# A change to a kernel

A Trainium2 kernel in raw Bass. Each change is traced through the code before it is run; then its result is given, and at the end why.

## The inputs

The reference program's inputs, by name, type and shape:

~~~text
x: float32 [8, 512, 256]
ctx_1024: float32 [8, 1601, 256]
L0_attn_past_kv: float32 [16, 16, 16]
L0_attn_W_qkv: float32 [256, 768]
L0_attn_gn_weight: float32 [16]
L0_attn_gn_bias: float32 [16]
L0_xattn_Wq: float32 [256, 256]
L0_xattn_bq: float32 [256]
L0_xattn_Wk: float32 [256, 256]
L0_xattn_bk: float32 [256]
L0_xattn_Wv: float32 [256, 256]
L0_xattn_bv: float32 [256]
L0_xattn_Wo: float32 [256, 256]
L0_xattn_bo: float32 [256]
L0_ffn_gate_w: float32 [8, 256]
L0_ffn_lb_bias: float32 [8]
L0_ffn_expert_gate_w: float32 [8, 128, 256]
L0_ffn_expert_up_w: float32 [8, 128, 256]
L0_ffn_expert_down_w: float32 [8, 256, 128]
L0_ffn_shared_gate_w: float32 [256, 256]
L0_ffn_shared_up_w: float32 [256, 256]
L0_ffn_shared_down_w: float32 [256, 256]
~~~

## The kernel

This version passes the check below. Parts that the changes do not touch are left out, as marked.

~~~python
from contextlib import ExitStack
import numpy as np
import concourse.bass as bass
from concourse import mybir
F32 = mybir.dt.float32
BF16 = mybir.dt.bfloat16
F32R = mybir.dt.float32r
ALU = mybir.AluOpType
ACT = mybir.ActivationFunctionType
AX = mybir.AxisListType
P = 128
B, T, D, H = 8, 512, 256, 16
HD = D // H
TT = T // P
KT = D // P
HT = P // HD
NT = B * TT
S = 1601
SC = -(-S // P)
EPS = 1e-5
def widths(total, step):
    return [min(step, total - i) for i in range(0, total, step)]
R_BANKS = 6
SPLIT_PASSES = ((1, 0), (0, 1), (0, 0))
Y_BANKS = (7, 6)
HPAIR = 2
R_BY_ACT = ("q", "k", "out")
def r_items(b):
    def score(c):
        return [("score", b, c, i) for i in range(TT)]
    def state(c):
        return [("state", b, c, f) for f in range(KT)]
# ... lines 33 to 46 stand in the diff
    with ExitStack() as ctx:
        def sb(name, shape, dt=F32):
            return ctx.enter_context(nc.sbuf_tensor(name, shape, dt))
        def sem(name):
            return ctx.enter_context(nc.semaphore(name))
        ps = ctx.enter_context(nc.psum_tensor("r_ps", [P, 8, 512], F32))
        ident = sb("r_ident", [P, P])
        decay = sb("r_decay", [P, H, P])
        qdecay = sb("r_qdecay", [P, KT, P])
        kscale = sb("r_kscale", [P, D])
# ... lines 57 to 62 left out
        past = sb("r_past", [P, KT, HD])
# ... lines 64 to 66 left out
        xn = sb("r_xn", [P, TT, D])
        xnT = [sb(f"r_xnT{part}", [P, KT, T], F32R) for part in ("_rounded", "_rest")]
# ... lines 69 to 72 left out
        kd = sb("r_kd", [P, TT, D])
        vz = sb("r_vz", [P, TT, H // 2, 4, HD])
        probs = sb("r_probs", [P, 2, H, P])
        state = sb("r_state", [P, TT, KT, P])
        stmp = sb("r_stmp", [P, KT, P])
        rT = sb("r_rT", [P, TT, KT, P])
        bst = sb("r_bst", [P, TT, 6])
        lmv = sb("r_lmv", [P, TT, 2])
        rbst = sb("r_rbst", [P, TT, 6])
# ... lines 82 to 87 stand in the diff
        std = sb("r_std", [P, TT])
        rstd = sb("r_rstd", [P, TT])
        ga = sb("r_ga", [P, KT])
        gbm = sb("r_gbm", [P, KT])
        y = sb("r_y", [P, KT, T])
        x_loaded, consts = sem("x_loaded"), sem("r_consts")
        filled, drained_v, drained_a = sem("r_filled"), sem("r_drained_v"), sem("r_drained_a")
# ... lines 95 to 100 stand in the diff
        x1_ready, vz_zero = sem("x1_ready"), sem("vz_zero")
        ident_loaded = sem("ident_loaded")
        rw_loaded, rw_rounded, rw_split = sem("rw_loaded"), sem("rw_rounded"), sem("rw_split")
        link_r = sem("r_link")
        NCONST = 10
        def wait_drained(engine, item):
            n = R_AT[item]
            engine.wait_ge(drained_a if item[0] in R_BY_ACT else drained_v, R_NTH[n])
        def read(engine, *item):
            engine.wait_ge(filled, R_AT[item] + 1)
            return ps[:, R_AT[item] % R_BANKS, :]
        block = ctx.enter_context(nc.Block())
        @block.sync
        def _(sp):
            sp.dma_start(x_all[:, 0:TT, :], io["x"][0].rearrange("(n p) d -> p n d", p=P)).then_inc(x_loaded, 16)
            sp.dma_start(ident[:], io["ident"]).then_inc(ident_loaded, 16)
            sp.dma_start(wqkv[:], io["wqkv"].rearrange("(k p) n -> p k n", p=P)).then_inc(rw_loaded, 16)
            for t, name in ((kscale, "kscale"), (qdecay, "qdecay"), (headmask, "headmask"),
# ... lines 119 to 121 left out
            for b in range(1, B):
                sp.wait_ge(x_loaded, 16 * b)
                sp.dma_start(x_all[:, b * TT:(b + 1) * TT, :],
                             io["x"][b].rearrange("(n p) d -> p n d", p=P)).then_inc(x_loaded, 16)
            cross_inputs.load(sp, io)
        @block.tensor
        def _(pe):
            def v_of(c, f):
                return vz[:, c, f * HT // 2:(f + 1) * HT // 2, 0:4:3, :]
# ... lines 131 to 137 stand in the diff
                if b:
                    pe.wait_ge(x1_ready, b * 2)
                for half in range(2):
                    for t in range(2):
                        for f in range(KT):
                            m = pe.transpose(ps[:, Y_BANKS[half], t * D + f * P:t * D + (f + 1) * P],
                                             y[:, f, (2 * half + t) * P:(2 * half + t + 1) * P], ident[:])
                    m.then_inc(y_filled, 1)
            def stats(b):
                pe.wait_ge(stats_ready, b + 1)
                pe.matmul(ps[:, R_BANKS, 0:2], meanw[:], rs2[:], start=True, stop=True).then_inc(stats_filled, 1)
            def turn_rows(b):
                pe.wait_ge(xn_ready, b + 1)
                for f in range(KT):
                    o = bank("xnT", b, f)
                    for t in range(TT):
                        m = pe.transpose(ps[:, o, t * P:(t + 1) * P], xn[:, t, f * P:(f + 1) * P], ident[:])
# ... lines 155 to 161 left out
            def project(kind, b):
                wait_drained(pe, ("xnT", b, KT - 1))
                part = 0 if kind == "q" else 1
                for f in range(KT):
                    product(ps[:, bank(kind, b, f), :],
                            lambda l, kk: w_parts[l][:, kk, part * D + f * P:part * D + (f + 1) * P],
                            lambda r, kk: xnT[r][:, kk, :]).then_inc(filled, 1)
            def values(b, c):
                o = bank("v", b, c)
                product(ps[:, o, D:2 * D], lambda l, kk: xnT[l][:, kk, c * P:(c + 1) * P],
# ... lines 172 to 177 left out
            def scores(b, c):
                banks = [bank("score", b, c, i) for i in range(TT)]
                for f in range(KT):
                    if c == 0:
                        pe.wait_ge(q_wide, b * KT * HPAIR + (f + 1) * HPAIR)
                    for i, o in enumerate(banks):
                        rows = slice(32 * i, 32 * (i + 1))
                        m = pe.matmul(ps[:, o, f * HPAIR * P:(f + 1) * HPAIR * P], kT[b % 2][rows, f, c * P:(c + 1) * P],
                                      qwide[b % 2][rows, f, :, c * P:(c + 1) * P], start=True, stop=True)
                        if f == KT - 1:
                            m.then_inc(filled, 1)
# ... lines 189 to 194 stand in the diff
            def output(b, c):
                wait_drained(pe, ("state", b, c - 1, KT - 1) if c else ("score", b, 0, TT - 1))
                if c == 1:
                    pe.wait_ge(q_decayed, b + 1)
                o = bank("out", b, c)
                for f in range(KT):
                    pe.matmul(ps[:, o, f * P:(f + 1) * P], past_bd[:, f, :], qT[b % 2][:, f, c * P:(c + 1) * P],
                              start=f == 0, stop=False, skip_group_check=True)
                    if c:
                        pe.matmul(ps[:, o, f * P:(f + 1) * P], state[:, c, f, :], qg[:, f, c * P:(c + 1) * P],
                                  start=False, stop=False, skip_group_check=True)
                for f in range(KT):
                    for odd in range(2):
                        for pair in range(HT // 2):
                            h = f * HT + 2 * pair + odd
                            m = pe.matmul(ps[32 * pair:32 * (pair + 1), o, f * P:(f + 1) * P],
                                          vz[:, c, h // 2, 2 * odd:2 * odd + 2, :].rearrange("p x d -> p (x d)"),
                                          probs[:, c % 2, h, :], start=False,
                                          stop=f == KT - 1 and odd == 1 and pair == HT // 2 - 1,
                                          tile_position=(0, 32 * pair), skip_group_check=True)
                m.then_inc(filled, 1)
            def batch(b):
                for c in range(TT):
                    values(b, c)
# ... lines 219 to 227 stand in the diff
                    turn_y(b - 1)
                scores(b, 2)
                if b < B - 1:
                    project("q", b + 1)
                states(b, 1)
                output(b, 1)
                scores(b, 3)
# ... lines 235 to 246 left out
            for b in range(B):
                batch(b)
            stats(B - 1)
            turn_y(B - 1)
        @block.scalar
        def _(act):
            def root(kind, b):
                act.wait_ge(var_ready, root_no(kind, b))
                nc.scalar.activation(std[:], var[:], ACT.Sqrt).then_inc(std_ready, 1)
            def widen(b, f):
                wait_drained(act, ("q", b, f))
# ... lines 258 to 263 stand in the diff
            def keep_q(b):
                for f in range(KT):
                    nc.scalar.activation(qT[b % 2][:, f, :], read(act, "q", b, f), ACT.Copy).then_inc(drained_a, 1)
                    widen(b, f)
            def keep_k(b):
                for f in range(KT):
                    nc.scalar.activation(kT[b % 2][:, f, :], read(act, "k", b, f), ACT.Copy).then_inc(drained_a, 1)
            def keep_out(b, c):
                nc.scalar.activation(rT[:, c].rearrange("p f t -> p (f t)"), read(act, "out", b, c)[:, 0:D],
# ... lines 273 to 281 stand in the diff
                    act.wait_ge(y_ready, b * KT)
                keep_out(b, 0)
                if b < B - 1:
                    keep_q(b + 1)
                if b:
                    root("second", b - 1)
                keep_out(b, 1)
# ... lines 289 to 302 stand in the diff
            root("second", B - 1)
        @block.gpsimd
        def _(pool):
            nc.gpsimd.memset(vz[:], 0.0).then_inc(vz_zero, 1)
            cross_inputs.preset(nc.gpsimd)
            pool.wait_ge(rw_rounded, 1)
            nc.gpsimd.tensor_tensor(w_parts[1][:], wqkv[:], w_parts[0][:], ALU.subtract).then_inc(rw_split, 1)
            pool.wait_ge(consts, 16 * NCONST)
            def decay_q(b):
# ... lines 312 to 315 left out
                nc.gpsimd.tensor_tensor(qg[:].rearrange("p k (c t) -> p k c t", c=TT),
                                        qT[b % 2][:].rearrange("p k (c t) -> p k c t", c=TT), qd,
                                        ALU.mult).then_inc(q_decayed, 1)
            def group_norm(b):
                pool.wait_ge(affine_ready, b + 1)
                nc.gpsimd.tensor_tensor(pool_carrier[:], ga[:], gbm[:], ALU.add)
                for f in range(KT):
                    nc.gpsimd.tensor_scalar(y[:, f, :].rearrange("p (c t) -> p c t", c=TT), rT[:, :, f, :], ga[:, f:f + 1], gbm[:, f:f + 1],
                                            ALU.mult, ALU.add).then_inc(y_ready, 1)
# ... lines 325 to 330 left out
        def _(dve):
            steps = [0]
            def link(ins):
                steps[0] += 1
                ins.then_inc(link_r, 1)
                dve.wait_ge(link_r, steps[0])
            def carry_wait():
                nc.vector.memset(carrier[:], 0.0)
            def row_moments(b):
                for t in range(TT):
                    ins = nc.vector.bn_stats(bst[:, t, :], x_all[:, b * TT + t, :])
                link(ins)
                carry_wait()
                for t in range(TT):
                    ins = nc.vector.bn_aggr(lmv[:, t, :], bst[:, t, :])
                link(ins)
# ... lines 347 to 360 stand in the diff
                    xb = x_all[:, b * TT + 2 * half:b * TT + 2 * half + 2, :]
                    nc.vector.tensor_tensor(xb, xb, ps[:, Y_BANKS[half], :].rearrange("p (t d) -> p t d", t=2),
                                            ALU.add).then_inc(x1_ready, 1)
                dve.wait_ge(x1_ready, b * 2 + 2)
                carry_wait()
                row_moments(b)
            def keep_second(b):
                out = ln2[:, b * TT:(b + 1) * TT, :]
                nc.vector.tensor_copy(out[:, :, 0], lmv[:, :, 0])
                dve.wait_ge(std_ready, root_no("second", b))
                link(nc.vector.reciprocal(out[:, :, 1], std[:]))
            def batch_moments(b):
                dve.wait_ge(chunk_stats, (b + 1) * TT)
                carry_wait()
                link(nc.vector.bn_aggr(rmv[:], rbst[:]))
                nc.vector.tensor_copy(rs2[:, 0:1], rmv[:, 0:1])
                nc.vector.scalar_tensor_tensor(out=rs2[:, 1:2], in0=rmv[:, 0:1], scalar=rmv[:, 0:1],
                                               in1=rmv[:, 1:2], op0=ALU.mult, op1=ALU.add).then_inc(stats_ready, 1)
            def batch_variance(b):
                dve.wait_ge(stats_filled, b + 1)
                link(nc.vector.tensor_copy(gs2[:], ps[:, R_BANKS, 0:2]))
                link(nc.vector.tensor_scalar(rmv[:, 0:1], gs2[:, 0:1], gs2[:, 0:1], None, ALU.mult))
                link(nc.vector.tensor_scalar(rmv[:, 1:2], gs2[:, 1:2], rmv[:, 0:1], EPS, ALU.subtract, ALU.add))
                nc.vector.tensor_copy(var[:], rmv[:, 1:2].broadcast_to([P, TT])).then_inc(var_ready, 1)
            def batch_affine(b):
                dve.wait_ge(std_ready, root_no("batch", b))
                link(nc.vector.reciprocal(rstd[:], std[:]))
                link(nc.vector.tensor_scalar(ga[:], gw[:], rstd[:, 0:1], None, ALU.mult))
                link(nc.vector.tensor_scalar(gbm[:], ga[:], gs2[:, 0:1], None, ALU.mult))
                nc.vector.tensor_tensor(gbm[:], gb[:], gbm[:], ALU.subtract).then_inc(affine_ready, 1)
            def keep_xnT(b):
                for f in range(KT):
                    o = read(dve, "xnT", b, f)
                    dve.wait_ge(rounded, b * KT + f + 1)
# ... lines 395 to 403 stand in the diff
                for i in range(TT):
                    o = read(dve, "score", b, c, i)
                    nc.vector.tensor_tensor(heads(probs[:, c % 2], i), o.rearrange("p (f t) -> p f t", f=KT),
                                            heads(decay, i), ALU.mult).then_inc(drained_v, 1)
            def states(b, c):
                for f in range(KT):
                    o = read(dve, "state", b, c, f)
                    if c == 0:
                        nc.vector.tensor_tensor(state[:, 1, f, :], o[:, 0:P], blockmask[:], ALU.mult).then_inc(drained_v, 1)
                    else:
                        wait_drained(dve, ("state", b, c - 1, f))
                        link(nc.vector.tensor_tensor(stmp[:, f, :], o[:, 0:P], blockmask[:], ALU.mult))
                        nc.vector.scalar_tensor_tensor(out=state[:, c + 1, f, :], in0=state[:, c, f, :],
                                                       scalar=chunkdecay[:, f:f + 1], in1=stmp[:, f, :],
                                                       op0=ALU.mult, op1=ALU.add).then_inc(drained_v, 1)
            def output(b, c):
                wait_drained(dve, ("out", b, c))
                nc.vector.bn_stats(rbst[:, c, :], rT[:, c].rearrange("p f t -> p (f t)")).then_inc(chunk_stats, 1)
# ... lines 422 to 433 stand in the diff
                values(b, 3)
# ... lines 435 to 443 stand in the diff
                if b:
                    second_moments(b - 1)
                states(b, 1)
                output(b, 1)
                if b:
# ... lines 449 to 458 stand in the diff
            mask_h = blockmask[:].rearrange("p (h e) -> p h e", h=HT).unsqueeze(1).broadcast_to([P, KT, HT, HD])
            for f in range(KT):
                ins = nc.vector.scalar_tensor_tensor(out=past_bd[:, f, :].rearrange("p (h e) -> p h e", h=HT),
# ... lines 462 to 468 stand in the diff
            batch_variance(B - 1)
            batch_affine(B - 1)
            second_moments(B - 1)
            keep_second(B - 1)
G = 4
GH = H // G
# ... lines 475 to 477 left out
XR = NB * HD
# ... lines 479 to 481 left out
FULL = S // 512
# ... lines 483 to 489 left out
NQ, NK = len(Q_COLS), len(K_COLS)
# ... lines 491 to 495 left out
BY_ACT = ("xnT", "q", "k", "v", "shift", "oT")
# ... lines 497 to 508 left out
def pieces_of(prev, following):
# ... lines 510 to 514 left out
    if prev:
        spread(0, (NORM_CHUNK, 4, 5, 7, 8), [("norm", G - 1), ("oT", 0), ("oT", 1), ("wo", 0), ("wo", 1)])
    for g in range(1, G):
        at[g][NORM_CHUNK].append(("norm", g - 1))
# ... lines 519 to 521 left out
    if following:
        q, k, v = q_pieces(), [k_pieces(f) for f in range(KT)], v_pieces()
        spread(0, (6, 9, 11, 12), [v[0], ("xnT", 0), ("xnT", 1), q[0]])
# ... lines 525 to 528 left out
def work_of(prev, following):
    first = [[[] for _ in range(SC)] for _ in range(G)]
    second = [[[] for _ in range(SC)] for _ in range(G)]
    early = 2 * 2 * AHEAD
    for g in range(G):
        if g < G - 1 or following:
# ... lines 535 to 537 left out
            for c in range(SC - AHEAD):
                n = 2 * -(-len(todo) // (2 * (SC - AHEAD - c)))
                first[g][c] += todo[0:2]
                second[g][c] += todo[2:n]
                todo = todo[n:]
            assert not todo
        if g < G - 2 or following:
            todo = maxima_items((g + 2) % G)[:early]
            for c in range(SC - AHEAD, SC):
                first[g][c] += todo[0:2]
                second[g][c] += todo[2:4]
                todo = todo[4:]
    pieces = pieces_of(prev, following)
    return [[(first[g][c], pieces[g][c], second[g][c]) for c in range(SC)] for g in range(G)]
def order(plan):
    return [item for group in plan for chunk in group for part in chunk for item in part]
def prologue_items():
    out = k_pieces(0) + [("xnT", f) for f in range(KT)] + q_pieces() + v_pieces()
# ... lines 556 to 562 left out
PLANS = [work_of(b > 0, b < B - 1) for b in range(B)]
PROLOGUE = prologue_items()
END = [("norm", G - 1), ("oT", 0), ("oT", 1), ("wo", 0), ("wo", 1)]
# ... lines 566 to 577 left out
def split_no(b, kind, f, i):
    if b == 0:
        ahead = {"q": NK + f * NQ, "k": f * (NK + KT * NQ)}
    else:
        ahead = {"q": f * NQ, "k": KT * NQ + f * NK}
    return b * SPLITS + ahead[kind] + i
class Stats:
    def __init__(self, nc, ctx):
        self.bst = ctx.enter_context(nc.sbuf_tensor("f_bst", [P, NT, 6], F32))
        self.mv = ctx.enter_context(nc.sbuf_tensor("f_mv", [P, NT, 2], F32))
        self.rows = (B - 1) * TT
class CrossInputs:
    def __init__(self, nc, ctx):
        def sb(name, shape):
            return ctx.enter_context(nc.sbuf_tensor(name, shape, F32))
        def sem(name):
            return ctx.enter_context(nc.semaphore(name))
# ... lines 595 to 599 left out
        self.vst = [sb(f"x_vst{g}", [P, SC, GH, HD + 1]) for g in range(G)]
# ... lines 601 to 619 left out
def cross_attention(nc, x_all, ln2, io, given, stats):
    with ExitStack() as ctx:
        def sb(name, shape, dt=F32):
            return ctx.enter_context(nc.sbuf_tensor(name, shape, dt))
        def sem(name):
            return ctx.enter_context(nc.semaphore(name))
# ... lines 626 to 642 left out
        xn, xnT = o_all, oT
# ... lines 644 to 651 left out
        filled, drained_v, drained_a = sem("w_filled"), sem("w_drained_v"), sem("w_drained_a")
        s_filled, exp_done, pv_used = sem("s_filled"), sem("exp_done"), sem("pv_used")
        pv_evac = sem("pv_evac")
        xn_ready, m_loaded = sem("x_xn_ready"), sem("m_loaded")
# ... lines 656 to 663 left out
        def split(engine, ops, dst, n, count, w):
            engine.wait_ge(drained_a, count)
            whole = rest[:, n % WHOLE, 0:w]
            ops.tensor_tensor(dst(0), whole, zero[:].broadcast_to([P, w]), ALU.add).then_inc(split_step, 1)
            engine.wait_ge(split_step, n + 1)
            ops.tensor_tensor(dst(1), whole, dst(0), ALU.subtract).then_inc(split_done, 1)
# ... lines 670 to 684 left out
        def _(sp):
# ... lines 686 to 692 left out
            def load_group(b, g, which="qk"):
                f, lo = g // 2, (g % 2) * GH * HD
# ... lines 695 to 699 left out
                for name, dst, src, parts in (("q", qst[g], q_dram, QPARTS), ("k", kst[g], k_dram, KPARTS)):
                    for half in range(2 if name in which else 0):
                        for n, part in enumerate(parts):
                            at = half * ROWS + n * HD
                            rows = src[b, f, part, lo:lo + GH * HD, :].rearrange("(j h d) c -> h d j c", h=2, d=HD)
                            sp.dma_start(dst[at:at + HD, :, :].bitcast(F32), rows[half]).then_inc(kq_loaded[g], 16)
# ... lines 706 to 750 left out
        def _(pe):
# ... lines 752 to 756 left out
            def fill(b, n, g=0):
                item = STREAM[n]
                kind = item[0]
                if n >= W_BANKS:
                    pe.wait_ge(drained_a if STREAM[n - W_BANKS][0] in BY_ACT else drained_v, NTH[n - W_BANKS])
                o = ps[:, WORK + n % W_BANKS, :]
                if kind == "xnT":
                    pe.wait_ge(xn_ready, b + 2)
                    for t in range(TT):
                        m = pe.transpose(o[:, t * P:(t + 1) * P], xn[:, t, item[1] * P:(item[1] + 1) * P], ident[:])
                elif kind == "q":
                    _, f, i = item
                    pe.wait_ge(drained_a, done(b, ("xnT", 1)))
                    c, w = Q_COLS[i]
                    for kk in range(KT):
                        m = pe.matmul(o[:, 0:w], wq[:, kk, f * P:(f + 1) * P], xnT[:, kk, c:c + w],
# ... lines 773 to 803 left out
                elif kind == "shift":
                    pe.wait_ge(drained_v, done(b, ("tails", item[1], PAIRS - 1, 1)))
# ... lines 806 to 809 left out
                elif kind == "norm":
# ... lines 811 to 813 left out
                elif kind == "oT":
                    pe.wait_ge(drained_v, done(b, ("norm", G - 1)))
# ... lines 816 to 826 left out
            def values(b, g, q):
# ... lines 828 to 836 left out
                for j in range(GH):
                    slot = (GH * x + issued(j)) % (2 * GH)
                    m = pe.matmul(ps[32 * j:32 * j + HD + 1, PV, :], vst[g][0:w, q, j, :],
# ... lines 840 to 843 left out
            def scores(b, g, c, pair):
                w = min(P, S - c * P)
                for h in (1, 0):
                    n = GH * (b * CHUNKS + g * SC + c) + issued(2 * pair + h)
                    if n >= S_BANKS:
                        pe.wait_ge(exp_done, n - S_BANKS + 1)
                    rows = slice(h * ROWS, h * ROWS + XR + MR)
                    pe.matmul(ps[0:w, n % S_BANKS, :], kst[g][rows, pair, c * P:c * P + w],
                              qst[g][rows, pair, :], start=True, stop=True).then_inc(s_filled, 1)
            def woven(b, g, c, pair, n, some):
                ahead = len(some) - 1 if some and all(item[0] == "max" for item in some) else 0
                for i in range(ahead):
                    fill(b, n + i, g)
                scores(b, g, c, pair)
                for i in range(ahead, len(some)):
# ... lines 859 to 864 left out
            for b in range(B):
                for g in range(G):
                    pe.wait_ge(m_loaded, MLOADS * (b * G + g + 1))
                    for c in range(SC):
                        first, pieces, second = PLANS[b][g][c]
# ... lines 870 to 872 left out
                        n = woven(b, g, c, 1, n + len(pieces), second)
# ... lines 874 to 882 left out
        def _(act):
            def drain(b, n, g=0):
# ... lines 885 to 893 left out
                elif kind == "v":
# ... lines 895 to 899 left out
                    nc.scalar.activation(v_all[0:w, c, :], o[0:w, 0:D], ACT.Copy).then_inc(drained_a, 1)
                elif kind == "xnT":
                    if b > 0:
                        act.wait_ge(drained_v, done(b, ("wo", 1)))
                    act.wait_ge(filled, n + 1)
                    nc.scalar.activation(xnT[:, item[1], :], o, ACT.Copy).then_inc(drained_a, 1)
                elif kind == "oT":
                    act.wait_ge(filled, n + 1)
                    nc.scalar.activation(oT[:, item[1], :], o, ACT.Copy).then_inc(drained_a, 1)
                elif kind == "shift":
# ... lines 910 to 912 left out
                    nc.scalar.activation(mrows[:], o[0:GH * MR, :], ACT.Copy).then_inc(drained_a, 1)
            def keep_whole(o, bias, i, w, n):
# ... lines 915 to 917 left out
                nc.scalar.activation(rest[:, i % WHOLE, 0:w], o[:, 0:w], ACT.Identity, bias=bias).then_inc(drained_a, 1)
            def evacuate(group):
                act.wait_ge(pv_used, group * SC)
                nc.scalar.activation(ou[:], ps[:, PV, :], ACT.Copy).then_inc(pv_evac, 1)
# ... lines 922 to 926 left out
            for b in range(B):
                for g in range(G):
                    for c in range(SC):
                        w = min(P, S - c * P)
                        for pair in range(2):
                            x = b * CHUNKS + g * SC + c
                            for s in range(GH * x + 2 * pair, GH * x + 2 * pair + 2):
# ... lines 934 to 936 left out
                                nc.scalar.activation(probs[0:w, s % (2 * GH), :], ps[0:w, s % S_BANKS, :],
                                                     ACT.Exp, scale=HD ** -0.5).then_inc(exp_done, 1)
                            if c == 1 and pair == 0 and (b or g):
                                if b and g == 0:
                                    act.wait_ge(drained_v, done(b - 1, ("norm", G - 2)))
                                elif b and g == 1:
                                    act.wait_ge(drained_v, done(b, ("norm", G - 1)))
                                elif g >= 2:
                                    act.wait_ge(drained_v, done(b, ("norm", g - 2)))
# ... lines 946 to 950 left out
            act.wait_ge(drained_v, done(B - 1, ("norm", G - 2)))
# ... lines 952 to 956 left out
        def _(pool):
            def place_v(g):
                for rows, lo, hi in ((P, 0, SC - 1), (S - (SC - 1) * P, SC - 1, SC)):
                    cols = slice(g * GH * HD, (g + 1) * GH * HD)
                    nc.gpsimd.tensor_tensor(
                        vst[g][0:rows, lo:hi, :, 0:HD],
                        v_all[0:rows, lo:hi, cols].rearrange("p c (j d) -> p c j d", d=HD),
                        bv[0:rows, cols].rearrange("p (j d) -> p j d", d=HD).unsqueeze(1).broadcast_to(
                            [rows, hi - lo, GH, HD]), ALU.add).then_inc(v_ready, 1)
            def add_bias(b):
                pool.wait_ge(xn_ready, b + 1)
                xb = x_all[:, b * TT:(b + 1) * TT, :]
                nc.gpsimd.tensor_tensor(xb, xb, bo[:].unsqueeze(1).broadcast_to([P, TT, D]), ALU.add).then_inc(biased, 1)
# ... lines 970 to 995 left out
        def _(dve):
            steps = [0]
            def link(ins):
                steps[0] += 1
                ins.then_inc(link_x, 1)
                dve.wait_ge(link_x, steps[0])
            def normalise(b):
                for t in range(TT):
                    row = b * TT + t
                    ins = nc.vector.tensor_scalar(xn[:, t, :], x_all[:, row, :], ln2[:, row, 0:1], ln2[:, row, 1:2],
                                                  ALU.subtract, ALU.mult)
                ins.then_inc(xn_ready, 1)
            def drain(b, n, g=0):
# ... lines 1009 to 1012 left out
                if kind == "max":
                    _, _, pair, half, t, i = item
                    nc.vector.tensor_reduce(out=mx[:, 2 * pair + half, t, i:i + 1], in_=o, axis=AX.X,
                                            op=ALU.max).then_inc(drained_v, 1)
                elif kind == "tails":
                    _, _, pair, half = item
                    ins = nc.vector.tensor_reduce(out=mx[:, 2 * pair + half, :, FULL],
# ... lines 1020 to 1023 left out
                    else:
                        ins.then_inc(drained_v, 1)
                elif kind == "norm":
                    lo = item[1] * GH * HD
                    if item[1] == 0 and b < B - 1:
                        dve.wait_ge(drained_a, done(b, ("xnT", 1)))
                    o4 = o.rearrange("p (t j e) -> p t j e", t=TT, j=GH)
                    link(nc.vector.reciprocal(rden[:], o4[:, :, :, HD]))
                    nc.vector.tensor_tensor(
                        o_all[:, :, lo:lo + GH * HD].rearrange("p t (j d) -> p t j d", d=HD),
                        o4[:, :, :, 0:HD], rden[:].unsqueeze(3).broadcast_to([P, TT, GH, HD]),
                        ALU.mult).then_inc(drained_v, 1)
                elif kind == "wo":
# ... lines 1037 to 1039 left out
                    nc.vector.tensor_tensor(xb, xb, o.rearrange("p (n d) -> p n d", n=2), ALU.add).then_inc(drained_v, 1)
            def shift_of(last, o, b, g):
# ... lines 1042 to 1048 left out
                nc.vector.tensor_tensor(mparts[:, :, :, 1], negm, mparts[:, :, :, 0],
                                        ALU.subtract).then_inc(drained_v, 1)
            def attended_moments():
                dve.wait_ge(drained_v, done(B - 1, ("wo", 1)))
                for t in range(stats.rows):
                    ins = nc.vector.bn_stats(stats.bst[:, t, :], x_all[:, t, :])
# ... lines 1055 to 1070 left out
            for b in range(B):
                for g in range(G):
                    for c in range(SC):
                        if g == 0 and c == 7 and b < B - 1:
                            dve.wait_ge(drained_a, done(b, ("oT", 1)) if b else done(LEADER, ("xnT", 1)))
# ... lines 1076 to 1084 left out
E = 8
# ... lines 1086 to 1091 left out
HTILES = NT // HALVES
# ... lines 1093 to 1108 left out
def feed_forward(nc, x_all, stats, io, out, rows):
    with ExitStack() as ctx:
        def sb(name, shape, dt=F32):
            return ctx.enter_context(nc.sbuf_tensor(name, shape, dt))
        def sem(name):
            return ctx.enter_context(nc.semaphore(name))
# ... lines 1115 to 1132 left out
        std = sb("f_std", [P, NT])
        rstd = sb("f_rstd", [P, NT])
        shift = sb("f_shift", [P, NT])
        xn = sb("f_xn", [P, NT, D])
        xnT = sb("f_xnT", [P, KT, NT * P])
        logitsT = sb("f_logitsT", [P, T])
        logits = sb("f_logits", [P, NT, E])
        score = sb("f_score", [P, NT, E])
# ... lines 1141 to 1143 left out
        second = sb("f_second", [P, NT, E])
# ... lines 1145 to 1178 left out
        var_ready, std_ready, xn_ready = sem("f_var"), sem("f_std_ready"), sem("f_xn_ready")
# ... lines 1180 to 1211 left out
        def wait_rows(engine, n):
            if n in BY_SCALAR:
                engine.wait_ge(xn_scaled, (BY_SCALAR.index(n) + 1) * TT)
            else:
                engine.wait_ge(xn_ready, by_vector.index(n) + 1)
        block = ctx.enter_context(nc.Block())
        @block.sync
        def _(sp):
# ... lines 1220 to 1230 left out
            for n in range(NG):
                h, i = divmod(n, HG)
                wait_rows(sp, n)
                sp.dma_start(rows.x[h][i * T:(i + 1) * T, :].rearrange("(t p) d -> p t d", p=P),
                             xn[:, n * TT:(n + 1) * TT, :]).then_inc(xn_stored[h], 16)
# ... lines 1236 to 1242 left out
            for n in range(NG):
                sp.wait_ge(down_drained, 2 * (n + 1))
                sp.wait_ge(added, TOPK * TT * (n + 1))
                sp.dma_start(out[n].rearrange("(t p) d -> p t d", p=P), x_all[:, n * TT:(n + 1) * TT, :]).then_inc(stored, 16)
# ... lines 1247 to 1403 left out
        def _(act):
            def root(n):
                act.wait_ge(var_ready, n + 1)
                nc.scalar.activation(std[:, ROOTS[n]], mv[:, ROOTS[n], 1], ACT.Sqrt).then_inc(std_ready, 1)
            def scale_rows(n):
                act.wait_ge(shift_ready, 1)
                for t in range(n * TT, (n + 1) * TT):
                    nc.scalar.activation(xn[:, t, :], x_all[:, t, :], ACT.Identity, bias=shift[:, t:t + 1],
                                         scale=rstd[:, t:t + 1]).then_inc(xn_scaled, 1)
            def keep_logitsT(h):
                act.wait_ge(logitsT_filled, h + 1)
                at_least(act, logits_filled, h)
                nc.scalar.activation(logitsT[:], ps[:, GATE, :], ACT.Copy).then_inc(logitsT_kept, 1)
            def keep_turned(n):
                for f in range(KT):
                    act.wait_ge(turned, n * KT + f + 1)
                    nc.scalar.activation(xnT[:, f, n * T:(n + 1) * T], ps[:, turn_bank(n) + f, :],
                                         ACT.Copy).then_inc(xnT_kept, 1)
            def sigmoid(h):
                act.wait_ge(logits_drained, h + 1)
                half = slice(h * HTILES, (h + 1) * HTILES)
                nc.scalar.activation(score[:, half, :], logits[:, half, :], ACT.Sigmoid).then_inc(score_ready, 1)
# ... lines 1426 to 1429 left out
            def keep_xT(q):
                act.wait_ge(xT_filled, q + 1)
                at_least(act, gu_filled, q - 1)
                nc.scalar.activation(xT[:, q % 2, :], ps[:, MISC + q % 2, 0:D], ACT.Copy).then_inc(xT_kept, 1)
# ... lines 1434 to 1437 left out
            def keep_y(q):
# ... lines 1439 to 1442 left out
                nc.scalar.activation(yt[:, k % Y_SLOTS, i, :], ps[:, DOWN + q % 2, 0:D], ACT.Copy).then_inc(y_kept, 1)
# ... lines 1444 to 1496 left out
        def _(dve):
            steps = [0]
            def link(ins):
                steps[0] += 1
                ins.then_inc(link_f, 1)
                dve.wait_ge(link_f, steps[0])
            def moments(tiles):
                for t in range(tiles.start, tiles.stop):
                    ins = nc.vector.bn_stats(bst[:, t, :], x_all[:, t, :])
                link(ins)
                for t in range(tiles.start, tiles.stop):
                    ins = nc.vector.bn_aggr(mv[:, t, :], bst[:, t, :])
                link(ins)
            def guard(n):
                nc.vector.tensor_scalar(mv[:, ROOTS[n], 1], mv[:, ROOTS[n], 1], EPS, None, ALU.add).then_inc(var_ready, 1)
            def invert(n):
                dve.wait_ge(std_ready, n + 1)
                link(nc.vector.reciprocal(rstd[:, ROOTS[n]], std[:, ROOTS[n]]))
            def find_shift(n):
                nc.vector.scalar_tensor_tensor(out=shift[:, ROOTS[n]], in0=mv[:, ROOTS[n], 0], scalar=-1.0,
                                               in1=rstd[:, ROOTS[n]], op0=ALU.mult, op1=ALU.mult).then_inc(shift_ready, 1)
            def normalise(n):
                for t in range(n * TT, (n + 1) * TT):
                    ins = nc.vector.tensor_scalar(xn[:, t, :], x_all[:, t, :], mv[:, t, 0:1], rstd[:, t:t + 1],
                                                  ALU.subtract, ALU.mult)
                ins.then_inc(xn_ready, 1)
            def keep_logits(h):
                dve.wait_ge(logits_filled, h + 1)
                filled = ps[:, GATE + 1, :].rearrange("p (t i e) -> p i t e", t=TT, i=HG)[:, :, :, 0:E]
                for i in range(HG):
                    ins = nc.vector.tensor_tensor(logits[:, h * HTILES + i * TT:h * HTILES + (i + 1) * TT, :], filled[:, i],
                                                  lb[:].unsqueeze(1).broadcast_to([P, TT, E]), ALU.add)
                ins.then_inc(logits_drained, 1)
            def multiply(number):
# ... lines 1531 to 1533 left out
                nc.vector.tensor_tensor(hid[:, number % 2, :], ps[:, UP, :], act_g[:, number % 2, :],
                                        ALU.mult).then_inc(hid_done, 1)
            def add_down(n):
                for half in range(2):
# ... lines 1538 to 1543 left out
                    nc.vector.tensor_tensor(xb, xb, ps[:, DOWN + half, :].rearrange("p (t d) -> p t d", t=2),
                                            ALU.add).then_inc(down_drained, 1)
                downs[0] += 2
            def choose(h):
                half = slice(h * HTILES, (h + 1) * HTILES)
                dve.wait_ge(score_ready, h + 1)
                for j in range(E):
                    for some, op in ((slice(0, j), ALU.is_ge), (slice(j + 1, E), ALU.is_gt)):
                        if some.start < some.stop:
                            ins = nc.vector.tensor_tensor(
# ... lines 1554 to 1560 left out
                for i in range(4):
                    a, b, by = cum[i % 2], cum[1 - i % 2], 2 ** i
                    ins = nc.vector.tensor_tensor(b[:, HTILES:, :], a[:, HTILES:, :], a[:, HTILES - by:2 * HTILES - by, :],
# ... lines 1564 to 1566 left out
                ins.then_inc(chosen_ready, 1)
# ... lines 1568 to 1602 left out
            def point_places(h, cs):
                ins = nc.vector.tensor_tensor(
                    to_place[:, cs, :], place_of[:, cs].unsqueeze(2).broadcast_to([P, cs.stop - cs.start, P]),
                    place_no[:].unsqueeze(1).broadcast_to([P, cs.stop - cs.start, P]), ALU.is_equal)
                if cs.stop == CHOICES:
                    ins.then_inc(placed, 1)
            def keep_second(h):
# ... lines 1610 to 1616 left out
                nc.vector.tensor_scalar(expert_of[:, h, :], tile_e[:], E - 1.0, float(P), ALU.min,
                                        ALU.mult).then_inc(tiles_ready, 1)
            def keep_ids(h):
# ... lines 1620 to 1622 left out
                nc.vector.scalar_tensor_tensor(out=ids[:, h, :], in0=id_parts[:, 1, :], scalar=float(P),
                                               in1=id_parts[:, 0, :], op0=ALU.mult, op1=ALU.add).then_inc(ids_ready, 1)
            def weigh_shares():
# ... lines 1626 to 1631 left out
                nc.vector.tensor_reduce(out=sums[:, E:2 * E], in_=chosen[:].rearrange("p n e -> p e n"), axis=AX.X,
                                        op=ALU.add).then_inc(sums_ready, 1)
            def weigh_tokens():
# ... lines 1635 to 1644 left out
                ins = nc.vector.tensor_reduce(out=weight[:, :, 0], in_=share[:], axis=AX.X, op=ALU.add)
                ins.then_inc(wmean_ready, 1)
                dve.wait_ge(wmean_ready, 1)
            def expert_multiply(q):
                dve.wait_ge(e_silu, q + 1)
                at_least(dve, eT_filled, q - 1)
                nc.vector.tensor_tensor(e_hid[:, q % 2, :], ps[:, GATE + q % 2, P:2 * P], e_act[:, q % 2, :],
                                        ALU.mult).then_inc(e_done, 1)
# ... lines 1653 to 1676 left out
            for t in (beats, cum[0], cum[1], etiles[0], etiles[1]):
                ins = nc.vector.memset(t[:], 0.0)
# ... lines 1679 to 1725 left out
def build(nc, io, out, stage=3):
    with ExitStack() as ctx:
        x_all = ctx.enter_context(nc.sbuf_tensor("x_all", [P, NT, D], F32))
        ln2 = ctx.enter_context(nc.sbuf_tensor("ln2", [P, NT, 2], F32))
# ... lines 1730 to 1744 left out
def shape_constants():
# ... lines 1746 to 1753 left out
    kscale = np.repeat(gamma[None, :] ** (P - i)[:, None].astype(f), HD, axis=1)
# ... lines 1755 to 1811 left out
~~~

## The check

Each version is built for the chip and then run in the instruction-level simulator with its race detector on. The run must end, and the outputs must be finite and agree with the reference within bounds. A version can fail by a data race, a semaphore race, a deadlock, NaN or inf, wrong values, a read of memory that it has not written, or a refusal by the build. The simulator fills memory that was never written with NaN and refuses most reads of bytes that still belong to an earlier tile. The race detector takes semaphore waits and drains, with what follows from them, as order. Queue order serves between TensorE's matmuls and transposes, except in the row-tile case below; on another engine it does not order a compute instruction's write after an earlier compute instruction's read, whatever the distance. It also counts as data races, when nothing orders them, two engines on one PSUM bank and 32-partition quadrant, reads included; two matmuls from different row tiles of one tiling mode into one bank and quadrant; and two Pool instructions in which different Q7 cores both read or both write the same 16 partitions, the cores being counted from each operand's start partition. A wait on an engine's compute instruction covers its earlier compute instructions. Most reads of SBUF or PSUM bytes last written under another tensor's name are refused, padding included.

## Change 1, to the kernel above

~~~diff
--- before.py
+++ after.py
@@ -33,14 +33,13 @@
     def ahead(kind):
         return [(kind, b + 1, f) for f in range(KT)] if b < B - 1 else []
     out = [[("out", b, c)] for c in range(TT)]
-    return ([("v", b, c) for c in range(TT)] + score(0) + score(1) + ahead("xnT") + state(0) + out[0] + score(2) + ahead("q")
+    return ([("v", b, c) for c in range(TT)] + score(0) + ahead("xnT") + score(1) + state(0) + out[0] + score(2) + ahead("q")
             + state(1) + out[1] + score(3) + ahead("k") + state(2) + out[2] + out[3])
 R_STREAM = [(kind, 0, f) for kind in ("xnT", "q", "k") for f in range(KT)] + [item for b in range(B) for item in r_items(b)]
 R_AT = {item: n for n, item in enumerate(R_STREAM)}
 R_NTH = [sum((item[0] in R_BY_ACT) == (last[0] in R_BY_ACT) for item in R_STREAM[:n + 1])
          for n, last in enumerate(R_STREAM)]
-R_ROOTS = [("norm", 0)] + [root for b in range(B) for root in (
-    [("norm", b + 1)] * (b < B - 1) + [("batch", b - 1), ("second", b - 1)] * (b > 0))] + [("batch", B - 1), ("second", B - 1)]
+R_ROOTS = [(kind, b) for b in range(B) for kind in ("batch", "second")]
 def root_no(kind, b):
     return R_ROOTS.index((kind, b)) + 1
 def retention(nc, x_all, ln2, io, cross_inputs):
@@ -82,6 +81,10 @@
         rmv = sb("r_rmv", [P, 2])
         rs2 = sb("r_rs2", [P, 2])
         gs2 = sb("r_gs2", [P, 2])
+        nbst = sb("r_nbst", [P, TT, 6])
+        nlmv = sb("r_nlmv", [P, TT, 2])
+        nvar, nstd = sb("r_nvar", [P, TT]), sb("r_nstd", [P, TT])
+        nrstd, nmr = sb("r_nrstd", [P, TT]), sb("r_nmr", [P, TT])
         var = sb("r_var", [P, TT])
         carrier = sb("r_carrier", [P, 1])
         pool_carrier = sb("r_pool_carrier", [P, KT])
@@ -95,6 +98,7 @@
         rounded, chunk_stats = sem("r_rounded"), sem("r_chunk_stats")
         var_ready, std_ready = sem("var_ready"), sem("std_ready")
         xn_ready, past_ready = sem("xn_ready"), sem("past_ready")
+        rows_var, rows_std, rows_scaled, v_kept = sem("r_rows_var"), sem("r_rows_std"), sem("r_rows_scaled"), sem("r_v_kept")
         q_wide, q_decayed = sem("q_wide"), sem("q_decayed")
         stats_ready, stats_filled = sem("stats_ready"), sem("stats_filled")
         affine_ready, y_ready, y_filled = sem("affine_ready"), sem("y_ready"), sem("y_filled")
@@ -131,7 +135,10 @@
             def bank(*item):
                 n = R_AT[item]
                 if n >= R_BANKS:
-                    wait_drained(pe, R_STREAM[n - R_BANKS])
+                    last = R_STREAM[n - R_BANKS]
+                    wait_drained(pe, last)
+                    if last[0] == "v":
+                        pe.wait_ge(v_kept, last[1] * TT + last[2] + 1)
                 return n % R_BANKS
             def turn_y(b):
                 pe.wait_ge(y_ready, (b + 1) * KT)
@@ -189,6 +196,7 @@
             def states(b, c):
                 if c == 0:
                     wait_drained(pe, ("v", b, TT - 1))
+                    pe.wait_ge(v_kept, (b + 1) * TT)
                 for f in range(KT):
                     pe.matmul(ps[:, bank("state", b, c, f), 0:P], kd[:, c, f * P:(f + 1) * P],
                               v_of(c, f), start=True, stop=True).then_inc(filled, 1)
@@ -219,9 +227,9 @@
                     if c == 1 and b:
                         stats(b - 1)
                 scores(b, 0)
-                scores(b, 1)
                 if b < B - 1:
                     turn_rows(b + 1)
+                scores(b, 1)
                 states(b, 0)
                 output(b, 0)
                 if b:
@@ -258,6 +266,19 @@
                 for x in range(HPAIR):
                     nc.scalar.activation(qwide[b % 2][:, f, x, :], qT[b % 2][:, f, :], ACT.Copy,
                                          scale=headmask[:, x:x + 1]).then_inc(q_wide, 1)
+            def root_rows(b):
+                act.wait_ge(rows_var, b + 1)
+                nc.scalar.activation(nstd[:], nvar[:], ACT.Sqrt).then_inc(rows_std, 1)
+            def normalise_rows(b):
+                act.wait_ge(rows_scaled, b + 1)
+                for t in range(TT):
+                    ins = nc.scalar.activation(xn[:, t, :], x_all[:, b * TT + t, :], ACT.Identity,
+                                               bias=nmr[:, t:t + 1], scale=nrstd[:, t:t + 1])
+                ins.then_inc(xn_ready, 1)
+            def keep_v(b, c):
+                wait_drained(act, ("v", b, c))
+                nc.scalar.activation(vz[:, c, :, 0:4:3, :], read(act, "v", b, c)[:, D:2 * D].rearrange(
+                    "p (h x d) -> p h x d", x=2, d=HD), ACT.Copy).then_inc(v_kept, 1)
             def round_rows(b):
                 for f in range(KT):
                     nc.scalar.activation(xnT[0][:, f, :], read(act, "xnT", b, f), ACT.Copy).then_inc(rounded, 1)
@@ -273,9 +294,13 @@
                                      ACT.Copy).then_inc(drained_a, 1)
             def batch(b):
                 if b < B - 1:
-                    root("norm", b + 1)
+                    normalise_rows(b + 1)
+                keep_v(b, 0)
+                keep_v(b, 1)
                 if b:
                     root("batch", b - 1)
+                keep_v(b, 2)
+                keep_v(b, 3)
                 if b < B - 1:
                     round_rows(b + 1)
                 if b:
@@ -289,14 +314,19 @@
                 if b < B - 1:
                     keep_k(b + 1)
                 keep_out(b, 2)
+                if b < B - 2:
+                    root_rows(b + 2)
                 keep_out(b, 3)
-            root("norm", 0)
+            root_rows(0)
+            normalise_rows(0)
             act.wait_ge(rw_loaded, 16)
             nc.scalar.activation(w_parts[0][:], wqkv[:], ACT.Copy).then_inc(rw_rounded, 1)
             round_rows(0)
             act.wait_ge(consts, 16 * NCONST)
             keep_q(0)
             keep_k(0)
+            act.wait_ge(vz_zero, 1)
+            root_rows(1)
             for b in range(B):
                 batch(b)
             root("batch", B - 1)
@@ -347,14 +377,24 @@
                 nc.vector.tensor_scalar(var[:], lmv[:, :, 1], EPS, None, ALU.add).then_inc(var_ready, 1)
             def normalise_moments(b):
                 dve.wait_ge(x_loaded, b * 16 + 16)
-                row_moments(b)
-            def normalise(b):
-                dve.wait_ge(std_ready, root_no("norm", b))
-                link(nc.vector.reciprocal(rstd[:], std[:]))
                 for t in range(TT):
-                    ins = nc.vector.tensor_scalar(xn[:, t, :], x_all[:, b * TT + t, :],
-                                                  lmv[:, t, 0:1], rstd[:, t:t + 1], ALU.subtract, ALU.mult)
-                ins.then_inc(xn_ready, 1)
+                    ins = nc.vector.bn_stats(nbst[:, t, :], x_all[:, b * TT + t, :])
+                link(ins)
+                if b:
+                    dve.wait_ge(rows_scaled, b)
+                for t in range(TT):
+                    ins = nc.vector.bn_aggr(nlmv[:, t, :], nbst[:, t, :])
+                link(ins)
+                if b:
+                    dve.wait_ge(rows_std, b)
+                nc.vector.tensor_scalar(nvar[:], nlmv[:, :, 1], EPS, None, ALU.add).then_inc(rows_var, 1)
+            def scale_rows(b):
+                dve.wait_ge(rows_std, b + 1)
+                if b:
+                    dve.wait_ge(xn_ready, b)
+                link(nc.vector.reciprocal(nrstd[:], nstd[:]))
+                nc.vector.scalar_tensor_tensor(out=nmr[:], in0=nlmv[:, :, 0], scalar=-1.0, in1=nrstd[:],
+                                               op0=ALU.mult, op1=ALU.mult).then_inc(rows_scaled, 1)
             def second_moments(b):
                 for half in range(2):
                     dve.wait_ge(y_filled, b * 2 + (half + 1))
@@ -395,9 +435,7 @@
                     nc.vector.tensor_tensor(xnT[1][:, f, :], o, xnT[0][:, f, :], ALU.subtract).then_inc(drained_v, 1)
             def values(b, c):
                 o = read(dve, "v", b, c)
-                nc.vector.tensor_tensor(kd[:, c, :], o[:, 0:D], kscale[:], ALU.mult)
-                nc.vector.tensor_copy(vz[:, c, :, 0:4:3, :], o[:, D:2 * D].rearrange(
-                    "p (h x d) -> p h x d", x=2, d=HD)).then_inc(drained_v, 1)
+                nc.vector.tensor_tensor(kd[:, c, :], o[:, 0:D], kscale[:], ALU.mult).then_inc(drained_v, 1)
             def scores(b, c):
                 def heads(of, i):
                     return of.rearrange("p (f i x) t -> p i f (x t)", f=KT, x=HPAIR)[:, i]
@@ -422,12 +460,8 @@
             def batch(b):
                 if b:
                     batch_moments(b - 1)
-                if b < B - 1:
-                    normalise_moments(b + 1)
                 values(b, 0)
                 values(b, 1)
-                if b < B - 1:
-                    normalise(b + 1)
                 if b:
                     batch_variance(b - 1)
                 values(b, 2)
@@ -435,9 +469,9 @@
                 if b:
                     batch_affine(b - 1)
                 scores(b, 0)
-                scores(b, 1)
                 if b < B - 1:
                     keep_xnT(b + 1)
+                scores(b, 1)
                 states(b, 0)
                 output(b, 0)
                 scores(b, 2)
@@ -449,10 +483,14 @@
                     keep_second(b - 1)
                 scores(b, 3)
                 states(b, 2)
+                if b < B - 2:
+                    normalise_moments(b + 2)
                 output(b, 2)
+                if b < B - 2:
+                    scale_rows(b + 2)
                 output(b, 3)
             normalise_moments(0)
-            normalise(0)
+            scale_rows(0)
             keep_xnT(0)
             dve.wait_ge(consts, 16 * NCONST)
             past_h = past[:].unsqueeze(2).broadcast_to([P, KT, HT, HD])
@@ -462,7 +500,8 @@
                                                      in0=past_h[:, f], scalar=float(D), in1=mask_h[:, f],
                                                      op0=ALU.mult, op1=ALU.mult)
             ins.then_inc(past_ready, 1)
-            dve.wait_ge(vz_zero, 1)
+            normalise_moments(1)
+            scale_rows(1)
             for b in range(B):
                 batch(b)
             batch_moments(B - 1)
~~~

### Trace

1. Hunks in order.
- Stream: `ahead("xnT")` moves between `score(0)` and `score(1)`; bank numbers shift. `R_ROOTS` loses "norm".
- New SBUF `nbst, nlmv, nvar, nstd, nrstd, nmr`; new semaphores `rows_var, rows_std, rows_scaled, v_kept`.
- PE `bank` and `states` wait on `v_kept`; `turn_rows(b+1)` goes before `scores(b,1)`.
- ACT gains `root_rows`, `normalise_rows` (writes `xn`), `keep_v` (reads a v bank, writes `vz`), and the `vz_zero` wait.
- DVE: `normalise_moments` uses the new buffers; `scale_rows` replaces `normalise`; `values` loses the `vz` copy; `keep_xnT` goes before `scores(b,1)`; moments for b+2 move to the end of batch b.

2. Stream order. PE, DVE and the list agree: score0, xnT, score1. Batch 0 positions: prologue 0-5, v 6-9, score0 10-13, xnT 14-15, score1 16-19, state0 20-21, out0 22. A batch holds 4+16+6+6+4=36 items, a multiple of 6, so the banks repeat. ACT-drained items q, k, out keep their order.

3. Roots. `var_ready` now rises only from `batch_variance` and `row_moments` in `second_moments`: batch 0, second 0, batch 1, and so on, matching `R_ROOTS`. Is `var` or `std` overwritten under a reader? `batch_variance(b)` writes `var` after `keep_second(b-1)` waited `std_ready` for second b-1. `row_moments` writes `var` after `batch_affine` waited for the batch root. For `std`: root batch b waits `var_ready` from `batch_variance(b)`, behind the linked reciprocal of `keep_second(b-1)`; root second b is behind the linked reciprocal of `batch_affine(b)`. For `rstd`: `batch_affine` links its reader. `bst`, `lmv`: the copy `out[:, :, 0]` from `lmv` precedes a link, which covers it before the next `bn_aggr`.

4. New row chain. `nbst` rewrite in call b follows the linked `bn_aggr` of b-1. `nlmv` rewrite waits `rows_scaled >= b`, raised by the `nmr` instruction, the last reader, which also covers the `nvar` instruction. `nvar` waits `rows_std >= b`. `nstd` in `root_rows(b)` waits `rows_var >= b+1`, behind the linked reciprocal of `scale_rows(b-1)`. `nrstd` and `nmr` wait `xn_ready >= b`, raised by the last activation of `normalise_rows(b-1)`. Calls run 0, 1, then 2..7 from batches 0..5, so counts reach 8. Arithmetic: x·rstd + (−mean·rstd), the form `scale_rows` of the feed-forward part already builds with `bias` and `scale` columns; the ScalarE page of the Trainium skill, "ScalarE: Activation LUTs", states both may be per-partition pointers.

5. `xn` write after read. `normalise_rows(b+1)` overwrites `xn`, read by `turn_rows(b)`. For b=0, ACT ran `round_rows(0)`, whose `read` waits `filled` for both xnT items. For later b, `round_rows(b)` ran in batch b-1. Ordered. `x_all` rows of b+1: loaded per DVE's `x_loaded` wait, reached through `rows_scaled`; the later DVE write in `second_moments(b+1)` follows `scale_rows(b+2)` waiting `xn_ready >= b+2` for b+1 ≤ 6; for 7 it follows `keep_xnT(7)`, behind PE's `xn_ready >= 8`.

6. v banks. ACT `keep_v` waits `wait_drained(act, ("v", b, c))`, so the DVE read of the bank is complete before ACT reads it. The next PE write to that bank goes through `bank`, which waits both `drained_v` and `v_kept >= b*4+c+1`. In batch 0, v0 (6, bank 0) is reused by score(0,0,2) (12), v3 (9) by xnT(1,1) (15). Closed.

7. `vz` write after read. Readers: PE `states` and `output`, last `output(b-1, 3)`. ACT's `keep_out(b-1, 3)` waits `filled` for that item before `keep_v(b, ·)`. First write waits `vz_zero`. Reads: `states(b,0)` waits `v_kept >= (b+1)*4` before any `output`. `kd` stays with DVE and `wait_drained(pe, ("v", b, 3))`.

8. `xnT` overwrite moved earlier. ACT `round_rows(b+1)` writes `xnT[0]`, read by PE `values(b,·)` and `project(·, b)`; `filled` for xnT follows them on PE. DVE's read of `xnT[0]` in `keep_xnT(b)` is covered through `keep_v` waiting on later `drained_v`. `xnT[1]` is likewise behind `filled`. Bank sharing: DVE waits `rounded` first.

9. `probs`. `scores(b,1)` writes slot 1, read by `output(b-1,3)`; `filled` for score1 follows. `output(b,0)` waits score(b,0,3) drained; `output(b,1)` waits state(b,0,1), which DVE drains after score1. Unchanged in substance.

10. Deadlock, prologue. ACT: root 0, normalise 0, round 0, keep q, k, `root_rows(1)` needs `rows_var >= 2`. DVE: `keep_xnT(0)`, then `normalise_moments(1)` (needs `x_loaded >= 32`, `rows_std >= 1`), `scale_rows(1)` needs `rows_std >= 2`, hence ACT past `keep_q(0)`, `keep_k(0)`. Those need PE projects, which need xnT drained (done), `rw_split` from Pool, and banks 2-5 fresh. Pool `decay_q(0)` does not gate them. Progress holds. `x_loaded`: SP waits each load before the next, so 16·k values are exact.

11. Deadlock, batch b. ACT `normalise_rows(b+1)` needs `scale_rows(b+1)`, done in batch b-1. PE: v0, v1, `stats(b-1)` (DVE `batch_moments`), v2, v3. DVE: values 0, 1, `batch_variance`, values 2, 3, `batch_affine` needs ACT root batch, after `keep_v` 0, 1 only. Score0 needs `v_kept` for v0, v1; `turn_rows` needs v2, v3, which ACT reaches after the root. DVE `keep_xnT` needs `round_rows`, next on ACT. Score1 banks 16-19 need score0 drained. State0 (20, 21) needs xnT drained. ACT `y_ready` wait needs Pool `group_norm(b-1)` after `affine_ready`. End of batch: ACT `keep_out(b,2)`, `root_rows(b+2)`, `keep_out(b,3)`; DVE `states(b,2)`, moments, `output(b,2)`, `scale_rows`, `output(b,3)`. Moments need `rows_std >= b+2`, given earlier; `scale_rows(b+2)` needs the root after `keep_out(b,2)`; PE out2 and out3 need states 1 and 2, drained before. No cycle.

12. Semaphore values. `xn_ready`: step 5 orders increment b+2 after `turn_rows(b)`. DVE's wait `xn_ready >= b+2` in `scale_rows(b+2)` precedes the increment b+3, which needs its `rows_scaled`. Each new semaphore has one incrementing engine, in order. Removed `carry_wait` in the new moments: `bn_aggr` now carries up to two waits (`link_r`, `rows_scaled`), the `nvar` instruction two, the reciprocal two. How the builder places several waits is in no printed line; `keep_xnT` has `filled` and `rounded` waits back to back, and `feed_forward.moments` omits the carrier. The Trainium skill does not say. This is the open risk. In the prologue, `dve.wait_ge(vz_zero, 1)` leaves with the `vz` copy, and DVE no longer touches `vz`.

13. Legality. `keep_v`: fp32 PSUM in, SBUF out, shapes [P,8,2,16] both, three free dims. Added SBUF is under 300 bytes per partition. Pool lines 312-315 and 325-330 are left out; `q_decayed` ordering is not altered by the diff.

14. Weighing. No certain fault is found. The riskiest new access is ACT reading a v bank that DVE also reads and PE then rewrites; `wait_drained(act, ("v", b, c))` and `pe.wait_ge(v_kept, ...)` in `bank` close it. The forecast is a pass.

Verdict before the run: it passes the check (chance of passing: 80 in 100).

### Result

The version passed the check. It also gave the right result on a Trainium2 chip.

## Why change 1 passed

A near version failed with a data race:

~~~text
PsumBankConflict: PSUM bank conflict (core 0): Activation READ(r_ps) and the earlier DVE READ(r_ps) both use PSUM bank 0, partitions 0-31, and nothing orders them: the earlier instruction is DVE instruction #27 and engine Activation is only synchronized with DVE instructions through #26.
Prior Instruction I-2535 : DVE TensorTensor wait:S[r_filled]>=7 out=[dt.float32@r_kd_set:[[1024, 128], [1, 256]]] in=[dt.float32@r_ps_set:[[4096, 128], [1, 256]], dt.float32@r_kscale_set:[[256, 128], [1, 256]]] op=AluOpType.mult  update:S[r_drained_v]++1
[cut]
~~~

From that version to this one:

~~~diff
--- before.py
+++ after.py
@@ -277,4 +277,5 @@
                 ins.then_inc(xn_ready, 1)
             def keep_v(b, c):
+                wait_drained(act, ("v", b, c))
                 nc.scalar.activation(vz[:, c, :, 0:4:3, :], read(act, "v", b, c)[:, D:2 * D].rearrange(
                     "p (h x d) -> p h x d", x=2, d=HD), ACT.Copy).then_inc(v_kept, 1)
~~~

The change gives each v bank a second reader. DVE's `values` still reads `o[:, 0:D]` for `kd`, and ACT's new `keep_v` reads `[:, D:2 * D]` for `vz`. Both wait on `filled` through `read`, and that wait alone would release them together.

The check counts two engines on one bank and quadrant as a race, reads included. The Trainium skill, "PSUM — Partial Sum Buffer", agrees: ScalarE and VectorE reads collide even on disjoint columns, with an error and wrong data.

The line `wait_drained(act, ("v", b, c))` closes it. "v" is not in `R_BY_ACT`, so ACT waits on `drained_v`, raised by the `kd` multiply. For ("v", 0, 0): position 6, bank 0, `filled >= 7`, `drained_v >= 3` after the two xnT drains.

The near version lacks that line, and its message matches: I-2535 writes `r_kd`, waits `r_filled>=7`, uses bank 0, and ACT is synchronized only through DVE #26 while the multiply is #27. The ACT read is likely `keep_v(0, 0)`. In the kernel before change 1, DVE alone read a bank while it held a v item. PE's later rewrite is held by `pe.wait_ge(v_kept, ...)` in `bank`; a version without that wait is not run.

The trace in hindsight. Step 6 decided it, naming both waits on the v bank; step 14 ranked that access first.

Step 11 is false in "Score1 banks 16-19 need score0 drained": those are stream positions. 16-19 reuse 10-13; 20, 21 reuse 14, 15 as stated, so only the word "banks" is wrong: the banks are 4, 5, 0, 1. Steps 2 and 11 also leave out the last batch: it has no `ahead` items, so it holds 30 items, not 36, and its score1 reuses the banks of v2, v3 and the first two score0 items; 30 is a multiple of 6 too, and `bank` makes the same waits, so the conclusions stand.

Step 10 rested on left-out lines for "Pool `decay_q(0)` does not gate them", and step 13 on the Pool lines. Step 12's doubt about several waits before one instruction without `carry_wait` is settled for this version: it built, passed and was right on the chip.

To carry over. When part of a PSUM evacuation moves to another engine, check that the two readers of the bank are ordered by a semaphore even if their columns are disjoint, and that the next TensorE write to the bank waits for both.
